# Self-attention, then a gated sum of 1x1, 3x3 and 5x5 sign convolutions

A Trainium2 kernel in Tile, and a series of changes to it. Each change is traced through the code, then its result is given.

Two 64-channel images share the 128 partitions as a pair, and the kernel walks blocks of 512 queries over all pairs. In each block TensorE makes scores, ScalarE exponentiates them into `e` tiles, and TensorE accumulates values into two `acc` banks while sums of exponentials give the denominators. `plan` hangs further work on numbered steps of the block: convolutions of the signs of earlier blocks, loads and means of the next pair, and the unary attention term. Tiles come from pools with a fixed number of slots per tag (two for `m` in `ps_m`, one per tag in `fp`), and generated semaphores order readers and writers. An epilogue finishes the last block and the gate, and `fit` counts denominators within `LOW` and `HIGH` to choose whether a guarded second path runs.

## The inputs

The reference program's inputs, by name, type and shape:

~~~text
x: float32 [8, 64, 64, 64]
L0_conv_wq: float32 [64, 64]
L0_conv_bq: float32 [64]
L0_conv_wk: float32 [64, 64]
L0_conv_bk: float32 [64]
L0_conv_wv: float32 [64, 64]
L0_conv_bv: float32 [64]
L1_conv_move1: float32 [1, 64, 1, 1]
L1_conv_w1: float32 [64, 64, 1, 1]
L1_conv_cb1: float32 [64]
L1_conv_gamma1: float32 [64]
L1_conv_beta1: float32 [64]
L1_conv_rm1: float32 [64]
L1_conv_rv1: float32 [64]
L1_conv_move3: float32 [1, 64, 1, 1]
L1_conv_w3: float32 [64, 64, 3, 3]
L1_conv_cb3: float32 [64]
L1_conv_gamma3: float32 [64]
L1_conv_beta3: float32 [64]
L1_conv_rm3: float32 [64]
L1_conv_rv3: float32 [64]
L1_conv_move5: float32 [1, 64, 1, 1]
L1_conv_w5: float32 [64, 64, 5, 5]
L1_conv_cb5: float32 [64]
L1_conv_gamma5: float32 [64]
L1_conv_beta5: float32 [64]
L1_conv_rm5: float32 [64]
L1_conv_rv5: float32 [64]
L1_conv_gw: float32 [64, 16]
L1_conv_gb: float32 [64]
~~~

## The kernel

This version passes the check below. Parts that the changes do not touch are left out, as marked.

~~~python
from contextlib import ExitStack
import concourse.bass as bass
import concourse.tile as tile
from concourse import mybir
from concourse._compat import with_exitstack
from concourse.masks import make_identity
F32 = mybir.dt.float32
BF16 = mybir.dt.bfloat16
I32 = mybir.dt.int32
AF = mybir.ActivationFunctionType
ALU = mybir.AluOpType
AX = mybir.AxisListType
PSUM = bass.MemoryType.PSUM
P = 128
C = 64
HH = 64
N = HH * HH
KS = (1, 3, 5)
QB = 512
NQ = N // QB
NK = N // P
ROWS = QB // HH
SPLIT = [slice(0, 224), slice(224, QB)]
H = C
BN_EPS = 1e-5
TAPS = [[(r, c) for r in range(k) for c in range(k)] for k in KS]
FIRST = [0, 1, 10, 35]
DRAM_TILES = (5, 11, 17, 23)
L0 = 40
PARTS = ((slice(0, 384), 1), (slice(384, QB), 4))
LOW, HIGH = 1e-20, 1e20
W_PO = P + 2
@with_exitstack
def conv_seq_kernel(ctx, tc, x, wqv, wk, wv, w1, w3, w5, wtap, gw, out):
    nc = tc.nc
    n_pairs = x.shape[0] * x.shape[1] // P
    xf = x.rearrange("b c h w -> (b c) (h w)")
    of = out.rearrange("b c h w -> (b c) (h w)")
    img = [slice(0, C), slice(C, P)]
    cp = ctx.enter_context(tc.tile_pool(name="const", bufs=1))
    xp = ctx.enter_context(tc.tile_pool(name="xp", bufs=2))
    bp = ctx.enter_context(tc.tile_pool(name="blocks", bufs=10))
    ep = ctx.enter_context(tc.tile_pool(name="ep", bufs=5))
    fp = ctx.enter_context(tc.tile_pool(name="fp", bufs=1))
    sm = ctx.enter_context(tc.tile_pool(name="small", bufs=2))
    dp = ctx.enter_context(tc.tile_pool(name="dram", bufs=2, space=bass.MemoryType.DRAM))
    ps_s = ctx.enter_context(tc.tile_pool(name="ps_s", bufs=2, space=PSUM))
    ps_a = ctx.enter_context(tc.tile_pool(name="ps_a", bufs=1, space=PSUM))
    ps_m = ctx.enter_context(tc.tile_pool(name="ps_m", bufs=2, space=PSUM))
    def m_tile(name):
        return ps_m.tile([P, QB], F32, tag="m", name=name)
    def x_tile(name):
        return xp.tile([P, N], F32, tag="x", name=f"x_{name}")
    def load_x(name, rows, queues=(nc.sync,)):
        xt = x_tile(name)
        for c in range(4):
# ... lines 57 to 59 left out
    wqv_s = cp.tile([P, P + 21], F32, tag="wqv", name="wqv_s")
    wq_s, vec = wqv_s[:, 0:P], wqv_s[:, P:]
    wk_s = cp.tile([P, P], F32, tag="wk", name="wk_s")
    wv_s = cp.tile([P, P], F32, tag="wv", name="wv_s")
    gw_s = cp.tile([P, P], F32, tag="gw", name="gw_s")
    w_all = xp.tile([P, 35 * C], F32, tag="x", name="w_all")
    w_tap = xp.tile([P, FIRST[3], C], F32, tag="v", name="w_tap")
# ... lines 67 to 84 left out
    ones = cp.tile([P, P], F32, tag="ones", name="ones")
    nc.vector.memset(ones, 1.0)
    ident = cp.tile([P, P], F32, tag="ident", name="ident")
    make_identity(nc, ident)
    wu = cp.tile([P, P], F32, tag="wu", name="wu")
    nc.gpsimd.memset(wu, 0.0)
    rec = cp.tile([P, 8], F32, tag="rec", name="rec")
    fit = cp.tile([P, 2, n_pairs * (NQ + 1) + 1], F32, tag="fit", name="fit")
    lim = cp.tile([P, 3], F32, tag="lim", name="lim")
    nc.vector.memset(lim[:, 0:1], -LOW)
    nc.vector.memset(lim[:, 1:2], HIGH)
    wt = cp.tile([P, FIRST[3], C], BF16, tag="wt", name="wt")
    wc = {
        k: cp.tile([P, k + 3, k * C], BF16, tag=f"wc{k}", name=f"wc{k}") for k in KS[1:]
# ... lines 99 to 101 left out
    sy = [[]] + [
        [
            cp.tile([P, HH + k - 1, HH + k - 1], BF16, tag=f"s{k}", name=f"s{k}")
# ... lines 105 to 112 left out
    mm = cp.tile([P, P], F32, tag="mm", name="mm")
    kb = cp.tile([P, 1], F32, tag="kb", name="kb")
    bv2 = cp.tile([P, 1], F32, tag="bv2", name="bv2")
    ngb = cp.tile([P, 1], F32, tag="ngb", name="ngb")
    inv = cp.tile([P, 3], F32, tag="inv", name="inv")
# ... lines 118 to 135 left out
    sf = cp.tile([P, 3], F32, tag="sf", name="sf")
    nm = cp.tile([P, 3], F32, tag="nm", name="nm")
# ... lines 138 to 147 left out
    scale = cp.tile([P, 3], F32, tag="scale", name="scale")
    frac = cp.tile([P, 3], F32, tag="frac", name="frac")
    sh3 = cp.tile([P, 3], F32, tag="sh3", name="sh3")
    shift = cp.tile([P, 1], F32, tag="shift", name="shift")
    def norms():
        nc.vector.reciprocal(inv, inv)
        nc.vector.tensor_tensor(inv, inv, gamma, ALU.mult)
# ... lines 155 to 161 left out
    diag = cp.tile([C, 3, C], F32, tag="diag", name="diag")
    nmb = cp.tile([P, 3, C], F32, tag="nmb", name="nmb")
    def mean_rows():
        for n in range(3):
            nc.vector.tensor_scalar(diag[:, n, :], ident[0:C, 0:C], nm[0:C, n : n + 1], None, ALU.mult)
    def mean_rows_out():
        pm = m_tile("nmb_p")
        nc.tensor.matmul(
            pm[:, 0 : 3 * C], ones[0:C, :], diag.rearrange("p n c -> p (n c)"), start=True, stop=True
        )
        nc.vector.tensor_copy(nmb, pm[:, 0 : 3 * C].rearrange("p (n c) -> p n c", c=C))
    def centre(n):
        ws = w_tap[:, FIRST[n] : FIRST[n + 1], :]
        nc.vector.tensor_tensor(
            ws, ws, nmb[:, n : n + 1, :].broadcast_to([P, len(TAPS[n]), C]), ALU.add
        )
    def weight_signs(n):
        nc.scalar.activation(
            wt[:, FIRST[n] : FIRST[n + 1], :], w_tap[:, FIRST[n] : FIRST[n + 1], :], AF.Sign
        )
    def tap_row(k, r):
        at = FIRST[k // 2] + k * r
        return wt[:, at : at + k, :].rearrange("p k c -> p (k c)")
    def weight_combinations(k):
        tt, ts, stt = nc.vector.tensor_tensor, nc.vector.tensor_scalar, nc.vector.scalar_tensor_tensor
        w, g = wc[k], [tap_row(k, r) for r in range(k)]
        e, o = (w[:, k + 1 + i, :] for i in range(2))
        def ones_():
            tt(e, g[0], g[2], ALU.add)
            if k == 5:
                tt(e, e, g[4], ALU.add)
                tt(o, g[1], g[3], ALU.add)
            tt(w[:, 0, :], e, o if k == 5 else g[1], ALU.add)
            tt(w[:, 1, :], e, o if k == 5 else g[1], ALU.subtract)
            if k == 5:
                ts(w[:, 0:2, :], w[:, 0:2, :], 5.0, None, ALU.mult)
        def twos(i, g):
            stt(e, g[k - 1], 4.0, g[k - 3], ALU.mult, ALU.add)
            if k == 5:
                stt(e, e, 4.0, g[0], ALU.mult, ALU.add)
                stt(o, g[3], 4.0, g[1], ALU.mult, ALU.add)
            for f in (2.0, -2.0):
                stt(w[:, i, :], o if k == 5 else g[1], f, e, ALU.mult, ALU.add)
                i += 1
        def ends():
            ts(e, g[0], 15.0 if k == 5 else 1.0, None, ALU.mult)
            ts(o, g[k - 1], -15.0 if k == 5 else 4.0, None, ALU.mult)
        steps = [ones_, lambda: twos(2, g)]
        if k == 5:
            steps.append(lambda: twos(4, g[::-1]))
        return steps + [ends]
    class Pair:
        def __init__(self, name, xt):
            self.name, self.x = name, xt
            self.dma = nc.sync.dma_start
            self.xs = sm.tile([P, 8], F32, tag="xs", name=f"xs_{name}")
# ... lines 218 to 220 left out
        def tile(self, pool, tag, i, shape=(P, QB), dtype=F32):
            return pool.tile(list(shape), dtype, tag=tag, name=f"{tag}_{self.name}_{i}")
        def mean_part(self, c, cols, scalar=False):
            if scalar:
                junk = sm.tile([P, N // 4], BF16, tag="cl", name=f"mean_{self.name}_{c}")
                nc.scalar.activation(
                    junk[:, 0 : cols.stop - cols.start],
                    self.x[:, cols],
                    AF.Identity,
                    accum_out=self.xs[:, c : c + 1],
                )
            else:
                nc.vector.tensor_reduce(self.xs[:, c : c + 1], self.x[:, cols], AX.X, ALU.add)
        def mean_sum(self, parts=4):
            self.xm = self.tile(sm, "xm", 0, (P, 1))
            nc.vector.tensor_reduce(self.xm, self.xs[:, 0:parts], AX.X, ALU.add)
# ... lines 237 to 242 left out
        def mean_scores_out(self):
            self.mx = self.tile(sm, "mx", 0, (P, 1))
            nc.vector.tensor_scalar(self.mx, self.pm[:, 0:1], 1.0 / N, None, ALU.mult)
        def minus_mean_scores(self):
            self.nmx = self.tile(sm, "nmx", 0, (P, 1))
            nc.vector.tensor_scalar(self.nmx, self.pm[:, 0:1], -1.0 / N, None, ALU.mult)
        def value_tiles(self):
            self.v = self.tile(xp, "v", 0, (P, NK, P))
            wx = self.wx = self.tile(sm, "wx", 0, (P, C + 2))
            for b in range(2):
                nc.vector.tensor_copy(wx[img[b], 0:C], wv_s[img[b], img[b]])
        def value_weights(self, tiles=True):
            if tiles:
                self.value_tiles()
            else:
                nc.vector.tensor_scalar(
                    self.wx[:, C + 1 : C + 2], self.pm[:, 0:1], -1.0 / (8 * N), None, ALU.mult
                )
            nc.vector.tensor_tensor(self.wx[:, C : C + 1], self.mx, kb, ALU.add)
        def early_queries(self, qb):
            q = self.q[qb] = self.tile(sm, "q", qb)
# ... lines 264 to 282 left out
        def early_columns(self, i0):
            if i0 == 0:
                self.add = self.tile(sm, "add", 0, (P, 2, 4, 2))
# ... lines 286 to 300 left out
        def early_exponentials(self, ps, j):
            e = ep.tile([P, 2, QB], F32, tag="e", name=f"e_{self.name}_e{j}")
# ... lines 303 to 307 left out
        def early_unary(self):
            self.eu = self.tile(sm, "eu", 0, (P, 2, NK))
            nc.scalar.activation(self.eu[:, :, 0:4], self.add[:, :, :, 0], AF.Exp)
        def mean_to_queries(self, qb):
            q = self.q[qb]
            nc.vector.tensor_scalar(q, q, self.mx, None, ALU.subtract)
        def values(self, g, unary=True):
# ... lines 315 to 327 left out
            if unary and g == 0:
                self.eu = self.tile(sm, "eu", 0, (P, 2, NK))
# ... lines 330 to 333 left out
        def unary_part(self, g):
            t = self.tile(sm, "cl", g)
# ... lines 336 to 344 left out
            else:
                if g == 1:
                    old, self.vu = self.vu, self.tile(fp, "vu", 0)
                else:
                    old = self.vu
                nc.vector.tensor_tensor(self.vu, old, t, ALU.add)
        def unary_sum(self):
            for w in (2 * P, P):
                nc.vector.tensor_tensor(
                    self.vu[:, 0:w], self.vu[:, 0:w], self.vu[:, w : 2 * w], ALU.add
                )
            nc.vector.tensor_reduce(self.vu[:, P : P + 2], self.eu, AX.X, ALU.add)
        def unary_end(self):
            self.po = misc_banks(f"po_{self.name}")
            for h in range(2):
                for b in range(2):
                    nc.tensor.matmul(
                        self.po[h][img[b], 0:W_PO], ones[img[h], 0:C], self.vu[img[h], 0:W_PO], start=True, stop=True
                    )
        def unary_out(self):
            po, junk = self.po, self.tile(sm, "cl", "o")[:, 0:P]
            su, raw, s2 = (self.tile(sm, n, 0, (P, w)) for n, w in (("su", 1), ("raw", 2), ("s2", 2)))
            for h in range(2):
                nc.vector.scalar_tensor_tensor(
                    junk, po[h][:, 0:P], 1.0, ident, ALU.mult, ALU.mult, accum_out=raw[:, h : h + 1]
                )
            nc.vector.tensor_copy(s2, po[0][:, P:W_PO])
            nc.vector.tensor_tensor(s2, s2, po[1][:, P:W_PO], ALU.add)
            for b in range(2):
                nc.vector.reciprocal(su[img[b]], s2[img[b], b : b + 1])
            self.su, self.ou = su, self.tile(sm, "ou", 0, (P, 1))
            nc.vector.scalar_tensor_tensor(self.ou, raw[:, 0:1], su, bv2, ALU.mult, ALU.add)
            nc.vector.scalar_tensor_tensor(self.ou, raw[:, 1:2], su, self.ou, ALU.mult, ALU.add)
        def check_unary(self, side):
            self.check(self.su, n_pairs * NQ + int(self.name), (side,))
        def shifted_unary(self):
            u = self.tile(sm, "u", 0, (P, 1))
            nc.vector.tensor_tensor(u, self.mx, kb, ALU.add)
            for b in range(2):
                nc.vector.tensor_scalar(wu[img[b], img[b]], ones[img[b], 0:C], u[img[b]], None, ALU.mult)
            us = self.tile(sm, "us", 0, (P, NQ))
            ux = self.tile(sm, "ux", 0, (P, NQ))
            um = self.tile(sm, "um", 0, (P, NQ))
            def logits(nb, again):
                pu = m_tile(f"pu_{self.name}_{nb}_{again}")
                nc.tensor.matmul(pu, wu, self.x[:, bass.ts(nb, QB)], start=True, stop=True)
                return pu
            for nb in range(NQ):
                nc.vector.tensor_reduce(um[:, nb : nb + 1], logits(nb, 0), AX.X, ALU.max)
            top = self.tile(sm, "top", 0, (P, 1))
            nc.vector.tensor_reduce(top, um, AX.X, ALU.max, negate=True)
            for nb in range(NQ):
                one = slice(nb, nb + 1)
                eu = self.tile(sm, "cl", f"e{nb}")
                nc.scalar.activation(eu, logits(nb, 1), AF.Exp, bias=top, accum_out=us[:, one])
                nc.vector.scalar_tensor_tensor(
                    eu, eu, 1.0, self.x[:, bass.ts(nb, QB)], ALU.mult, ALU.mult, accum_out=ux[:, one]
                )
            su = self.tile(sm, "su", 1, (P, 1))
            xu = self.tile(sm, "xu", 0, (P, 1))
            nc.vector.tensor_reduce(su, us, AX.X, ALU.add)
            nc.vector.tensor_reduce(xu, ux, AX.X, ALU.add)
            nc.vector.reciprocal(su, su)
            nc.vector.tensor_tensor(xu, xu, su, ALU.mult)
            po = m_tile(f"pw_{self.name}")
            nc.tensor.matmul(po[:, 0:1], wv_s, xu, start=True, stop=True)
            self.ou = self.tile(sm, "ou", 0, (P, 1))
            nc.vector.tensor_tensor(self.ou, po[:, 0:1], bv2, ALU.add)
        def check(self, r, i, sides=(0, 1)):
            w = r.shape[-1]
            for side in sides:
                if w <= 8:
                    junk = self.tile(sm, "ck", f"{i}_{side}", (P, 8), BF16)
                else:
                    junk = self.tile(fp, "rc", f"ck_{i}_{side}", dtype=BF16)
                nc.scalar.activation(
                    junk[:, 0:w],
                    r,
                    AF.Sign,
                    bias=lim[:, side : side + 1],
                    scale=1.0 - 2.0 * side,
                    accum_out=fit[:, side, i : i + 1],
                )
        def query_tiles(self, qb, two=None):
            self.pq = (two or misc_banks)(f"pq_{self.name}_{qb}")
# ... lines 430 to 437 left out
        def queries_out(self, qb):
            q = self.q[qb] = self.tile(sm, "q", qb)
            nc.vector.tensor_scalar(q[img[0]], self.pq[0][img[0]], self.mx[img[0]], None, ALU.subtract)
            nc.scalar.activation(q[img[1]], self.pq[1][img[1]], AF.Identity, bias=self.nmx[img[1]])
        def copy_x(self, qb, row):
            self.xc = self.tile(fp, "xc", qb, (P, SPLIT[1].stop - SPLIT[1].start))
# ... lines 444 to 456 left out
        def split_queries_out(self, qb):
            q = self.q[qb] = self.tile(sm, "q", qb)
# ... lines 459 to 461 left out
        def scores(self, qb, j, neg=None, part=(slice(0, QB), 1), exp=True):
# ... lines 463 to 465 left out
            ps = ps_s.tile([P, 2, QB], F32, tag="s", name=f"ps_{name}")
# ... lines 467 to 481 left out
            e = ep.tile([P, 2, QB], F32, tag="e", name=f"e_{name}")[:, :, 0 : n * w]
            nc.scalar.activation(e, ps[:, :, 0 : n * w], AF.Exp, scale=1.0 / 8.0)
            return e
        def weighted(self, qb, j, e, part=(slice(0, QB), 1)):
            cols, n = part
            w = cols.stop - cols.start
            if j == 0:
                self.acc[qb] = acc_banks(f"acc_{self.name}_{qb}_{cols.start}")
            for t in range(n * j, n * j + n):
                at = (t - n * j) * w
                for b in range(2):
                    for h in range(2):
                        nc.tensor.matmul(
                            self.acc[qb][h][img[b], 0:w],
                            self.v[img[h], t, img[b]],
                            e[img[h], b, at : at + w],
                            start=(t == 0),
                            stop=(t == NK - 1),
                        )
        def summed(self, qb, j, e, dram=False, begin=nc.vector):
# ... lines 502 to 505 left out
            elif j == 1:
                self.es[qb] = self.tile(sm, "es", qb, (P, 2, QB))[:, :, 0 : e.shape[-1]]
# ... lines 508 to 510 left out
        def weighted_out(self, qb, cols=slice(0, QB)):
            acc, w = self.acc.pop(qb), cols.stop - cols.start
            if cols.start == 0:
                self.o[qb] = [self.tile(fp, f"o{h}", qb) for h in range(2)]
            nc.scalar.copy(self.o[qb][0][:, cols], acc[0][:, 0:w])
            nc.vector.tensor_copy(self.o[qb][1][:, cols], acc[1][:, 0:w])
        def add_in_dram(self, qb, e, first=False):
            if first:
                self.sent = self.tile(dp, "es", qb, (4, 32, 4, QB // 2))
# ... lines 520 to 525 left out
        def send(self, qb):
            self.add_in_dram(qb, self.es.pop(qb))
        def gather(self, qb):
            self.parts = self.tile(ep, "e", f"parts_{qb}", (P, 4, QB // 2))
# ... lines 530 to 534 left out
        def fold_first(self, qb):
            two = [self.parts[:, 2 * i : 2 * i + 2, :] for i in range(2)]
            nc.vector.tensor_tensor(two[0], two[0], two[1], ALU.add)
            self.rc = self.tile(fp, "rc", qb, (P, QB // 2))
# ... lines 539 to 549 left out
        def spread(self, qb):
            rows = self.tile(dp, "rc", qb, (4, QB // 2))
            nc.sync.dma_start(out=rows, in_=self.rc[0:P:32, :])
            self.r[qb] = self.tile(fp, "r", qb)
            for b in range(2):
# ... lines 555 to 557 left out
                )
        def fold_parts(self, qb, w, n):
            es = self.es[qb]
            while n > 1:
                n //= 2
                nc.vector.tensor_tensor(
                    es[:, :, 0 : n * w], es[:, :, 0 : n * w], es[:, :, n * w : 2 * n * w], ALU.add
                )
        def sums_wide(self, qb, part=(slice(0, QB), 1), more=None):
            cols, n = part
            w = cols.stop - cols.start
            sums = m_tile(f"su_{self.name}_{qb}_{cols.start}")
            es = self.es.pop(qb)
            data = [es[:, :, i * w : (i + 1) * w] for i in range(n if more is None else 1)]
            if more is not None:
                data = [more[:, :, i * w : (i + 1) * w] for i in range(n)] + data
            for i, e in enumerate(data):
                for b in range(2):
                    nc.tensor.matmul(
                        sums[img[b], 0:w],
                        ones[:, 0:C],
                        e[:, b, :],
                        start=(i == 0),
                        stop=(i == len(data) - 1),
                    )
            self.sums_p = sums, cols.start
        def reciprocals_wide(self, qb, cols):
            if cols.start == 0:
                self.r[qb] = self.tile(fp, "r", qb)
            for a in range(cols.start, cols.stop, P):
                c = slice(a, min(a + P, cols.stop))
                sums, at = self.sums_p
                nc.vector.reciprocal(self.r[qb][:, c], sums[:, c.start - at : c.stop - at])
        def added(self, qb, cols=slice(0, QB)):
            if cols.start == 0:
                self.x2[qb] = self.tile(bp, "x2", qb)
            o = self.o[qb]
            nc.vector.tensor_tensor(self.x2[qb][:, cols], o[0][:, cols], o[1][:, cols], ALU.add)
        def finish(self, qb, cols=slice(0, QB)):
            x2 = self.x2[qb][:, cols]
            nc.vector.tensor_tensor(x2, x2, self.r[qb][:, cols], ALU.mult)
            nc.vector.scalar_tensor_tensor(
                x2, x2, self.ou, self.x[:, bass.ts(qb, QB)][:, cols], ALU.add, ALU.add
            )
        def added_out(self, qb, cols):
            acc, w = self.acc.pop(qb), cols.stop - cols.start
            o = self.o[qb][0][:, cols]
            nc.scalar.copy(o, acc[0][:, 0:w])
            nc.vector.tensor_tensor(self.x2[qb][:, cols], o, acc[1][:, 0:w], ALU.add)
        def check_block(self, qb, side):
            self.check(rec, int(self.name) * NQ + qb, (side,))
        def join_blocks(self):
            y = [self.tile(sm, "cl", f"j{p}", (P, 2 * QB), BF16) for p in (P, C)]
            self.joint = y, self.tile(sm, "es", "j", (P, 2 * QB))
# ... lines 612 to 615 left out
        def signs(self, qb, r0=0, r1=ROWS, copy=None):
            if qb not in self.y1:
                self.y1[qb] = [
                    sm.tile([p, QB], BF16, tag=f"y{p}", bufs=4, name=f"y{p}_{self.name}_{qb}")
# ... lines 620 to 623 left out
            (copy or self.dma)(out=y[1][img[0], cols], in_=y[0][img[1], cols])
        def signs_wide(self, qb, n, r0=0, r1=ROWS, copies=()):
            pad, w = pads[n], HH + KS[n] - 1
            rows = slice(qb * ROWS + r0 + pad, qb * ROWS + r1 + pad)
            nc.scalar.activation(
                sy[n][0][:, rows, pad : pad + HH],
                self.x2[qb][:, r0 * HH : r1 * HH].rearrange("p (h w) -> p h w", w=HH),
                AF.Sign,
                bias=move[:, n : n + 1],
            )
            if copies is not None:
                self.copy_signs(qb, n, r0, r1, copies or (self.dma,) * 2)
        def begin_lines(self):
            t, at, self.lines = self.tile(fp, "vu", "lines", (P, 2 * QB), BF16), 0, []
# ... lines 638 to 641 left out
            for n in (1, 2):
                nc.vector.memset(self.lines[n][:, -pads[n] :, :], 0.0)
        def row_sums(self, n, y0, y1):
            pad, out = pads[n], self.lines[n][:, y0 + pads[n] - L0 : y1 + pads[n] - L0, :]
            nr = y1 - y0
            if n == 0:
                at = y0 % ROWS * HH
                src = self.y1[y0 // ROWS][0][:, at : at + nr * HH].rearrange("p (h w) -> p h w", w=HH)
            else:
                src = sy[n][0][:, y0 + pad : y1 + pad, :]
            with nc.allow_low_precision(reason="sums of 64 signs"):
                nc.vector.tensor_reduce(out[:, :, pad], src[:, :, pad : pad + HH], AX.X, ALU.add)
            for d in range(1, pad + 1):
                if d == 1:
                    old = out[:, :, pad : pad + 1].broadcast_to([P, nr, 2])
                else:
                    old = out[:, :, pad - d + 1 : pad + d : 2 * d - 2]
                nc.vector.tensor_tensor(
                    out[:, :, pad - d : pad + d + 1 : 2 * d],
                    old,
                    src[:, :, pad + d - 1 : pad + HH - d + 1 : HH + 1 - 2 * d],
                    ALU.subtract,
                )
# ... lines 665 to 678 left out
        def gate_lines_out(self):
            n_rows = N // HH - L0
            self.gl = self.tile(sm, "mx", "gl", (P, 1))
            z = self.zl[:, 0 : 3 * n_rows].rearrange("p (k r) -> p k r", k=3)
            junk = self.tile(fp, "xc", "gl", (P, 3, n_rows))
            nc.vector.scalar_tensor_tensor(
                junk, z, 1.0, scale.unsqueeze(2).broadcast_to([P, 3, n_rows]), ALU.mult, ALU.mult, accum_out=self.gl
            )
        def copy_tile(self):
            self.sc = self.tile(xp, "v", "sc", (P, W5, W5), BF16)
            self.sc3 = self.tile(xp, "x", "sc3", (P, W3, W3), BF16)
            for t, w, pad in ((self.sc, W5, 2), (self.sc3, W3, 1)):
                for r in (0, w - pad):
                    nc.vector.memset(t[:, r : r + pad, :], 0.0)
        def copy_signs(self, qb, n, r0, r1, copies):
            rows = slice(qb * ROWS + r0 + pads[n], qb * ROWS + r1 + pads[n])
            for b in range(2):
# ... lines 696 to 698 left out
        def combine(self, k, y, d, f, t):
# ... lines 700 to 705 left out
            def one(i, r):
                return f[:, i, :, r * w : r * w + w]
            def ends(f):
                return t[:, 2 * k + 2 : 2 * k + 6, :].rearrange("p (q f) w -> p q (f w)", f=2)
            def plus_minus(i, a, by, b):
                for r in range(2):
                    out, op = t[:, i + 2 * r : i + 2 * r + 2, :], (ALU.add, ALU.subtract)[r]
# ... lines 713 to 718 left out
                def differences():
                    tt(d, y[:, 0:10, :], y[:, 2:12, :], ALU.subtract)
                    nc.vector.tensor_scalar(d4, d, 4.0, None, ALU.mult)
# ... lines 722 to 750 left out
        def rows5(self, qb):
            y = sy[2][0][:, qb * ROWS : qb * ROWS + 12, :]
            d = [self.tile(fp, f"o{i}", f"d{qb}", (P, 10, W5), BF16) for i in range(2)]
            f = self.tile(fp, "r", f"f{qb}", (P, 4, 2, 2 * W5), BF16)
            self.t5 = self.tile(fp, "t5", qb, (P, 16, W5), BF16)
            self.steps5 = self.combine(5, y, d, f, self.t5)
        def rows3(self, qb):
            y = sy[1][0][:, qb * ROWS : qb * ROWS + 10, :]
            rows = self.tile(fp, "o0", f"d3_{qb}", (P, 14, W3), BF16)
            f = rows[:, 10:14, :].rearrange("p (q f) w -> p q (f w)", q=2).unsqueeze(1)
            d, self.t3 = rows[:, 0:10, :], self.tile(fp, "t3", qb, (P, 12, W3), BF16)
# ... lines 762 to 766 left out
        def row_copies(self, k):
            if k == 5:
                ec = self.tile(fp, "ec", 0, (P, 4 * W5 + 12 * W3), BF16)
# ... lines 770 to 796 left out
        def sum_tile(self, qb):
            return bp.tile([P, QB], F32, tag="sb", bufs=9, name=f"sb_{self.name}_{qb}")
        def gap_column(self):
            if self.gap is None:
                self.gap, self.n_gaps = self.tile(sm, "gap", 0, (P, 2 * NQ)), 0
            self.n_gaps += 1
            return self.gap[:, self.n_gaps - 1 : self.n_gaps]
        def begin_rows(self, qb):
            self.s[qb] = self.sum_tile(qb)
            nc.scalar.activation(self.s[qb], self.z1, AF.Identity, bias=shift, scale=scale[:, 0:1])
        def hold(self, z, i, n, by, vector=False):
            if self.t is None:
                tile_ = self.tile(fp, "pt", 0, (P, 14, 2 * HH))
# ... lines 810 to 816 left out
        def join(self, z, i, n):
            out = self.t[:, i : i + n, :].rearrange("p n w -> p (n w)")
            nc.vector.scalar_tensor_tensor(out, z, frac[:, 1:2], out, ALU.mult, ALU.add)
        def sums_of_pairs(self):
            t = self.t.rearrange("p (k s) (q w) -> p k s q w", s=2, w=HH)
            for r, op in enumerate((ALU.add, ALU.subtract)):
                nc.vector.tensor_tensor(
                    self.pairs[:, :, :, r, :], t[:, 0:3, 0], t[:, 0:3, 1], op
                )
        def odd_powers(self):
            for n, by in ((1, 2.0), (2, 0.5)):
                d = self.pairs[:, n, :, 1, :]
# ... lines 829 to 844 left out
        def rows(self, qb):
            return qb * ROWS, ROWS, self.y1[qb]
        def joint_rows(self, r0, r1):
            y = [t[:, r0 * HH : r1 * HH] for t in self.joint[0]]
            return N // HH - 2 * ROWS + r0, r1 - r0, y
# ... lines 850 to 864 left out
        def convs_out(self, rows, z, n):
# ... lines 866 to 876 left out
            for h in range(len(z[n])):
# ... lines 878 to 880 left out
                )
        def last_rows(self, halves, z1, z3, z5):
            w = halves[0][1] * HH
            into = {0: z1, 1: z3, 2: z5}
            def sums(h):
                qb, at = divmod(halves[h][0] * HH, QB)
                if qb not in self.s:
                    self.s[qb] = self.sum_tile(qb)
                return self.s[qb][:, at : at + w]
            def tap(n, i):
                r, c = TAPS[n][i]
                for h, b in ((0, 0), (1, 1), (0, 1), (1, 0)):
                    own = sy[n][0] if h == b else (self.sc3, self.sc)[n - 1]
                    nc.tensor.matmul(
                        into[n][h][img[b], :].rearrange("p (h w) -> p h w", w=HH),
                        wt[img[h], FIRST[n] + i, :],
                        own[img[h], bass.ds(halves[h][0] + r, halves[h][1]), c : c + HH],
                        start=(i == 0),
                        stop=(i == len(TAPS[n]) - 1),
                    )
            def one():
                for h in range(2):
                    for b in range(2):
                        self.conv_tap(halves[h], [[z1[h]]], b, 0, 0, 0, True, True)
            def out1(h):
                nc.scalar.activation(sums(h), z1[h], AF.Identity, bias=shift, scale=scale[:, 0:1])
            def add(n, h, by=None):
                s = sums(h)
                by = scale[:, n : n + 1] if by is None else by
                nc.vector.scalar_tensor_tensor(s, into[n][h], by, s, ALU.mult, ALU.add)
            three, five = ([lambda n=n, i=i: tap(n, i) for i in range(len(TAPS[n]))] for n in (1, 2))
            return one, three, five, out1, add
        def gate_mean(self):
            self.ga, self.gl = self.tile(sm, "ga", 0, (P, 1)), None
# ... lines 915 to 919 left out
        def gate_logits(self):
            self.pg = m_tile(f"pg_{self.name}")
            cols = [self.ga] + ([] if self.gl is None else [self.gl])
            for i, col in enumerate(cols):
                for b in range(2):
                    nc.tensor.matmul(
                        self.pg[img[b], 0:1],
                        gw_s[img[b], img[b]],
                        col[img[b]],
                        start=(i == 0),
                        stop=(i == len(cols) - 1),
                    )
        def gate(self):
            self.gate_logits()
            self.gate_out()
        def gate_out(self):
            self.gt = self.tile(sm, "gt", 0, (P, 1))
            nc.scalar.activation(self.gt, self.pg[:, 0:1], AF.Exp, bias=ngb, scale=-1.0 / N)
            nc.vector.tensor_scalar(self.gt, self.gt, 1.0, None, ALU.add)
            nc.vector.reciprocal(self.gt, self.gt)
        def store(self, qb, rows, parts=1):
            s, x2, w = self.s.pop(qb), self.x2.pop(qb), QB // parts
            for i in range(parts):
                c = bass.ts(i, w)
                nc.vector.scalar_tensor_tensor(s[:, c], s[:, c], self.gt, x2[:, c], ALU.mult, ALU.add)
                self.dma(out=of[rows, qb * QB + i * w : qb * QB + (i + 1) * w], in_=s[:, c])
    def mix(q, c, one=None, two=None):
        seqs = {}
        for b in range(2):
            own, copy = [], []
            if q is not None:
                own += ["q", None, None, None]
            if c is not None:
                t1, t3, t5 = [[(n, i) for i in range(KS[n] ** 2)] for n in range(3)]
                half0, half1 = (own, copy) if b == 0 else (copy, own)
                n0 = (35 + len(own)) // 2 - 10 - len(half0)
# ... lines 956 to 999 left out
            def products(k, *names):
                return [((k, n), i, 0.25) for n in names for i in range(k)]
# ... lines 1002 to 1052 left out
    def one_bank(name):
        return [m_tile(name)]
    def banks(pool, tag):
        def two(name):
            t = pool.tile([P, 2, QB], F32, tag=tag, name=name)
            return [t[:, 0, :], t[:, 1, :]]
# ... lines 1059 to 1061 left out
    def score_tiles(name):
        return [ps_s.tile([P, 2, QB], F32, tag="s", name=f"{name}_{h}")[:, 0, :] for h in range(2)]
    def acc_banks(name):
        return [ps_a.tile([P, QB], F32, tag=f"acc{h}", name=f"{name}_{h}") for h in range(2)]
    def misc_banks(name):
        return [m_tile(f"{name}_{h}") for h in range(2)]
    def rows_of(pr):
        return slice(pr * P, (pr + 1) * P)
    def attend(pairs, early):
        pending = None
        n_blocks = n_pairs * NQ
        def block(g):
            return pairs[g // NQ], g % NQ
        def rows(g):
            return pairs[g // NQ], pairs[g // NQ].rows(g % NQ)
        def plan(g):
            at = {}
            def put(i, f, *a):
                at.setdefault(i, []).append((f, a))
            pr, qb = divmod(g, NQ)
            def nx():
                return pairs[pr + 1]
            if g >= 1:
# ... lines 1085 to 1087 left out
                put(0, p.gather, b)
            def both():
                q = block(g + 1) if g + 1 < n_blocks else None
                mix_rows(q, rows(g - 3) if g >= 3 else None)
            if g >= 1:
                put(0, both)
            if qb == 4 and pr + 1 < n_pairs:
                put(1, lambda: nx().mean_scores())
                put(1, lambda: nx().mean_scores_out())
                put(1, lambda: nx().minus_mean_scores())
                put(2, lambda: nx().value_weights())
            if qb == 0 and pr >= 1 or g == 1:
                put(2 if pr else 3, pairs[g // NQ].unary_end)
                put(2 if pr else 3, pairs[g // NQ].unary_out)
                for side in range(2):
                    put(5 + side, pairs[g // NQ].check_unary, side)
            if g == 1:
                put(5, mean_rows_out)
            if g >= 3:
                p3, b3 = block(g - 3)
                put(1, p3.begin_rows, b3)
                put(2, p3.sums_of_pairs)
                put(3, p3.odd_powers)
                put(3, p3.end_products, b3)
                put(4, p3.add_pair, b3, 0)
                put(8, p3.add_pair, b3, 1)
                put(9, p3.add_pair, b3, 2)
            if g >= 1:
                put(5, p.fold_first, b)
# ... lines 1117 to 1149 left out
            if g == 0:
# ... lines 1151 to 1154 left out
                put(31, pairs[0].unary_sum)
                for i, n in enumerate((2, 1, 0)):
                    put(8 + 8 * i, weight_mean, n)
                    put(12 + 8 * i, weight_scale, n)
                put(28, mean_rows)
            if g == 1:
                for i, n in enumerate((2, 1, 0)):
                    put(7 + 3 * i, centre, n)
                    put(8 + 3 * i, weight_signs, n)
                for i, f in enumerate(weight_combinations(5) + weight_combinations(3)):
                    put(17 + 2 * i, f)
            if g == 2:
                put(10, norms)
            if pr + 1 < n_pairs:
                if qb == 2:
                    def begin():
                        pairs[pr + 1] = Pair(str(pr + 1), x_tile(str(pr + 1)))
                    def load(cols):
                        nc.sync.dma_start(out=nx().x[:, cols], in_=xf[rows_of(pr + 1), cols])
                    put(1, begin)
                    for c in range(8):
                        put(9 + 2 * c, load, bass.ts(c, N // 8))
                if qb == 3:
                    for c in range(8):
                        cols = slice(c * QB, (c + 1) * QB)
                        put(14 + 2 * c, lambda c=c, cols=cols: nx().mean_part(c, cols, True))
                    put(30, lambda: nx().mean_sum(8))
                if qb >= 4:
                    for h in range(2):
                        i = 2 * (qb - 4) + h
                        put(14 + 8 * h, lambda i=i: nx().values(i))
                        put(17 + 8 * h, lambda i=i: nx().unary_part(i))
                    if qb == NQ - 1:
                        put(28, lambda: nx().unary_sum())
            if g == n_blocks - 1:
                put(1, pairs[-1].join_blocks)
            return at
        def plan_last():
# ... lines 1193 to 1195 left out
            def put(i, f, *a):
                at.setdefault(i, []).append((f, a))
            p, b = pairs[-1], NQ - 1
            cols = first[0]
            r1 = cols.stop // HH
            put(6, p.row_sums, 0, L0, 48)
            for i, n in enumerate((2, 1, 0)):
                put(22 + i, p.row_sums, n, 48, 56)
            put(18, p.gate_mean)
            put(NK, p.weighted_out, b, cols)
            put(NK + 1, p.added, b, cols)
            put(NK + 1, p.sums_wide, b, first)
            put(NK + 1, p.reciprocals_wide, b, cols)
            put(NK + 2, p.finish, b, cols)
            put(NK + 3, lambda: p.check(p.r[b][:, cols], n_blocks - 1))
            put(NK + 4, p.signs_wide, b, 2, 0, r1)
            put(NK + 5, p.signs_wide, b, 1, 0, r1)
            put(NK + 6, p.signs, b, 0, r1)
            return at
        for g in range(n_blocks):
            pr, qb = divmod(g, NQ)
            last = g == n_blocks - 1
            at = plan_last() if last else plan(g)
            p = pairs[pr]
            parts = PARTS if last else ((slice(0, QB), 1),)
            steps = [(part, j) for part in parts for j in range(NK // part[1])]
            for i, (part, j) in enumerate(steps):
# ... lines 1223 to 1233 left out
        p, b = pairs[-1], NQ - 1
        def run(rounds):
            for f in rounds:
                f()
        part = PARTS[1]
        cols = part[0]
        r0, r1 = cols.start // HH, ROWS
        y0, y1 = N // HH - ROWS + r0, N // HH
        rows_p = rows_of(n_pairs - 1)
        z3, z5 = [], score_banks(f"z{p.name}_5")
        z1 = []
        halves = p.rows(NQ - 3), p.joint_rows(0, ROWS)
        one, three, five, out1, add = p.last_rows(halves, z1, z3, z5)
        run(five[0:2])
        p.fold_parts(b, cols.stop - cols.start, part[1])
        p.sums_wide(b, part, pending[1][2])
        for n in (2, 1):
            p.row_sums(n, N // HH - ROWS, y0)
        p.reciprocals_wide(b, cols)
        pending[0].weighted(*pending[1], pending[2])
        z1 += score_banks(f"z{p.name}_1")
        one()
        p.added_out(b, cols)
        for side in range(2):
            p.check(p.r[b][:, cols], n_pairs * (NQ + 1), (side,))
        p.finish(b, cols)
        p.row_sums(0, N // HH - ROWS, y0)
        z3 += acc_banks(f"z{p.name}_3")
        run(five[2:4])
        run(three)
        nb_ = sm.tile([P, 1], F32, tag="nb", name="nb")
        nc.vector.tensor_reduce(nb_, fit, AX.XY, ALU.add)
        nc.vector.tensor_scalar(nb_, nb_, n_pairs * (16.0 * NQ + 2.0) - 16.0 + 2 * QB, None, ALU.is_equal)
        p.signs_wide(b, 2, r0, r1, None)
        p.row_sums(2, y0, y1)
        p.signs_wide(b, 1, r0, r1, None)
        p.row_sums(1, y0, y1)
        p.signs(b, r0, r1, nc.gpsimd.tensor_copy)
        p.row_sums(0, y0, y1)
        for n in (2, 1):
            p.copy_signs(b, n, r0, r1, (nc.gpsimd.tensor_copy,) * 2)
        p.gate_lines()
        out1(0)
# ... lines 1277 to 1279 left out
        run(five[4:6])
        p.gate_logits()
        pb = m_tile("pb")
        nc.tensor.matmul(pb[:, 0:1], ones, nb_, start=True, stop=True)
        run(five[6:])
        add(1, 1)
        good = sm.tile([P, 1], I32, tag="good", name="good")
        nc.vector.tensor_copy(good, pb[:, 0:1])
        p.gate_out()
        by = sm.tile([P, 1], F32, tag="nb", name="by")
        nc.vector.tensor_tensor(by, scale[:, 2:3], p.gt, ALU.mult)
        for i in range(NQ - 3):
            p.store(i, rows_p, parts=2 if i == 0 else 1)
        for h in range(2):
            add(2, h)
            p.store(NQ - 3 + h, rows_p)
        w = QB // 2
        _, z3 = (ps_s.tile([P, 2, QB], F32, tag="s", name=f"z{p.name}_{n}") for n in ("none", "7_3"))
        z1, z5 = m_tile(f"z{p.name}_7_1"), acc_banks(f"z{p.name}_7_5")
        for i in range(2):
            p.conv_tap(p.joint_rows(ROWS, 2 * ROWS), [[z1]], i, 0, 0, 0, True, True)
        halves = [p.joint_rows(ROWS + h * ROWS // 2, ROWS + (h + 1) * ROWS // 2) for h in range(2)]
        _, three, five, _, add = p.last_rows(halves, None, [z3[:, h, 0:w] for h in range(2)], [z[:, 0:w] for z in z5])
        run(three)
        run(five)
# ... lines 1305 to 1349 left out
    with tc.If(n_good < P):
        neg = fp.tile([P, QB], F32, tag="t5", name="neg")
        nc.vector.memset(neg, 0.0)
        with tc.For_i(0, n_pairs * P, P) as row:
# ... lines 1354 to 1366 left out
            for qb in range(NQ):
                mix((p, qb), None)
                for h in range(QB // P):
                    part = sm.tile([P, 2, NQ], F32, tag="part", name=f"part_{qb}_{h}")
                    for kb_ in range(NQ):
                        ps = ps_s.tile([P, 2, QB], F32, tag="s", name=f"px_{qb}_{h}_{kb_}")
# ... lines 1373 to 1381 left out
                    nm = sm.tile([P, 2], F32, tag="nmx", name=f"nmx_{qb}_{h}")
# ... lines 1383 to 1411 left out
def kernel(**inputs):
# ... lines 1413 to 1421 left out
    def conv(name):
        return np.asarray(inputs["L1_conv_" + name])
# ... lines 1424 to 1451 left out
    args = [
        nc.dram_tensor(n, a.shape, mybir.dt.from_np(a.dtype), kind="ExternalInput").ap()
        for n, a in arrays.items()
    ]
    res = nc.dram_tensor("out", arrays["in_x"].shape, F32, kind="ExternalOutput").ap()
# ... lines 1457 to 1461 left out
~~~

## The check

Each version is built for the chip and then run in the instruction-level simulator with its race detector on. The run must end, and the outputs must be finite and agree with the reference within bounds. A version can fail by a data race (a PSUM bank conflict among them), a semaphore race, a deadlock, NaN or inf, wrong values, a read of memory that it has not written, or a refusal by the build. The simulator fills memory that was never written with NaN and refuses most reads of bytes that still belong to an earlier tile. Tile gives a tile its slot at its first write; tiles of one tag take their slots in the order in which the code first writes them, while other ready work may be reordered; a deadlock over slots is found when the kernel is built.

## Change 1, to the kernel above

~~~diff
--- before.py
+++ after.py
@@ -372,11 +372,10 @@
             nc.vector.tensor_tensor(s2, s2, po[1][:, P:W_PO], ALU.add)
             for b in range(2):
                 nc.vector.reciprocal(su[img[b]], s2[img[b], b : b + 1])
-            self.su, self.ou = su, self.tile(sm, "ou", 0, (P, 1))
+            self.check(su, n_pairs * NQ + int(self.name))
+            self.ou = self.tile(sm, "ou", 0, (P, 1))
             nc.vector.scalar_tensor_tensor(self.ou, raw[:, 0:1], su, bv2, ALU.mult, ALU.add)
             nc.vector.scalar_tensor_tensor(self.ou, raw[:, 1:2], su, self.ou, ALU.mult, ALU.add)
-        def check_unary(self, side):
-            self.check(self.su, n_pairs * NQ + int(self.name), (side,))
         def shifted_unary(self):
             u = self.tile(sm, "u", 0, (P, 1))
             nc.vector.tensor_tensor(u, self.mx, kb, ALU.add)
@@ -1099,8 +1098,6 @@
             if qb == 0 and pr >= 1 or g == 1:
                 put(2 if pr else 3, pairs[g // NQ].unary_end)
                 put(2 if pr else 3, pairs[g // NQ].unary_out)
-                for side in range(2):
-                    put(5 + side, pairs[g // NQ].check_unary, side)
             if g == 1:
                 put(5, mean_rows_out)
             if g >= 3:
~~~

The change removes `check_unary` and its two scheduled steps, and has `unary_out` check both sides of `su` right after the reciprocals. Two things are to be checked: whether both halves of `su` are written before `check` reads them, and whether each pair's column of `fit` is still written for both sides before the reduction into `nb_`.

`su` is one `(P, 1)` tile. The loop runs `nc.vector.reciprocal(su[img[b]], s2[img[b], b : b + 1])` on partitions 0 to 63 and then on 64 to 127, and `self.check(su, ...)` stands after it. Both of its ScalarE activations read all 128 partitions, so each depends on both vector writes, and generated semaphores hold ScalarE until they are done. The later vector instructions only read `su`, so nothing waits in a circle.

`check` defaults to `sides=(0, 1)`, so one call writes `fit[:, 0, i : i + 1]` and `fit[:, 1, i : i + 1]` with `i = n_pairs * NQ + int(self.name)`, the same columns that the two `check_unary` steps wrote. `unary_out` is put once per pair: at `g == 1` for pair 0, and at `qb == 0` for each later pair. `tensor_reduce(nb_, fit, AX.XY, ALU.add)` comes after the block loop and depends on all of these writes. Width 1 times two sides gives the 2 per pair in `n_pairs * (16.0 * NQ + 2.0)`. Each `ck` tile is released by its own activation.

Verdict: it passes the check.

Result: the version passed the check.

## Change 2, to the kernel above

This one passes the check and is taken as given; a later change starts from it.

~~~diff
--- before.py
+++ after.py
@@ -25,7 +25,10 @@
 BN_EPS = 1e-5
 TAPS = [[(r, c) for r in range(k) for c in range(k)] for k in KS]
 FIRST = [0, 1, 10, 35]
+WEIGHT_PARTS = [(2, 10, 17), (2, 17, 23), (2, 23, 29), (2, 29, 35), (1, 1, 6), (1, 6, 10), (0, 0, 1)]
 DRAM_TILES = (5, 11, 17, 23)
+MEAN_STEPS = (5, 6, 7, 12, 13, 22, 24, 26)
+LOAD_FIRST = (9, 16, 17, 19, 21, 23, 25, 25)
 L0 = 40
 PARTS = ((slice(0, 384), 1), (slice(384, QB), 4))
 LOW, HIGH = 1e-20, 1e20
@@ -170,15 +173,11 @@
             pm[:, 0 : 3 * C], ones[0:C, :], diag.rearrange("p n c -> p (n c)"), start=True, stop=True
         )
         nc.vector.tensor_copy(nmb, pm[:, 0 : 3 * C].rearrange("p (n c) -> p n c", c=C))
-    def centre(n):
-        ws = w_tap[:, FIRST[n] : FIRST[n + 1], :]
-        nc.vector.tensor_tensor(
-            ws, ws, nmb[:, n : n + 1, :].broadcast_to([P, len(TAPS[n]), C]), ALU.add
-        )
-    def weight_signs(n):
-        nc.scalar.activation(
-            wt[:, FIRST[n] : FIRST[n + 1], :], w_tap[:, FIRST[n] : FIRST[n + 1], :], AF.Sign
-        )
+    def centre(n, t0, t1):
+        ws = w_tap[:, t0:t1, :]
+        nc.vector.tensor_tensor(ws, ws, nmb[:, n : n + 1, :].broadcast_to([P, t1 - t0, C]), ALU.add)
+    def weight_signs(t0, t1):
+        nc.scalar.activation(wt[:, t0:t1, :], w_tap[:, t0:t1, :], AF.Sign)
     def tap_row(k, r):
         at = FIRST[k // 2] + k * r
         return wt[:, at : at + k, :].rearrange("p k c -> p (k c)")
@@ -943,6 +942,8 @@
                 c = bass.ts(i, w)
                 nc.vector.scalar_tensor_tensor(s[:, c], s[:, c], self.gt, x2[:, c], ALU.mult, ALU.add)
                 self.dma(out=of[rows, qb * QB + i * w : qb * QB + (i + 1) * w], in_=s[:, c])
+        def gated(self, qb):
+            nc.vector.scalar_tensor_tensor(self.s[qb], self.s[qb], self.gt, self.x2[qb], ALU.mult, ALU.add)
     def mix(q, c, one=None, two=None):
         seqs = {}
         for b in range(2):
@@ -1107,7 +1108,7 @@
                 p3, b3 = block(g - 3)
                 put(1, p3.begin_rows, b3)
                 put(2, p3.sums_of_pairs)
-                put(3, p3.odd_powers)
+                put(3 if qb else 4, p3.odd_powers)
                 put(3, p3.end_products, b3)
                 put(4, p3.add_pair, b3, 0)
                 put(8, p3.add_pair, b3, 1)
@@ -1158,13 +1159,13 @@
                     put(12 + 8 * i, weight_scale, n)
                 put(28, mean_rows)
             if g == 1:
-                for i, n in enumerate((2, 1, 0)):
-                    put(7 + 3 * i, centre, n)
-                    put(8 + 3 * i, weight_signs, n)
+                for i, (n, t0, t1) in enumerate(WEIGHT_PARTS):
+                    put(7 + i, centre, n, t0, t1)
+                    put(8 + i, weight_signs, t0, t1)
                 for i, f in enumerate(weight_combinations(5) + weight_combinations(3)):
                     put(17 + 2 * i, f)
             if g == 2:
-                put(10, norms)
+                put(2, norms)
             if pr + 1 < n_pairs:
                 if qb == 2:
                     def begin():
@@ -1173,11 +1174,11 @@
                         nc.sync.dma_start(out=nx().x[:, cols], in_=xf[rows_of(pr + 1), cols])
                     put(1, begin)
                     for c in range(8):
-                        put(9 + 2 * c, load, bass.ts(c, N // 8))
+                        put(9 + 2 * c if pr else LOAD_FIRST[c], load, bass.ts(c, N // 8))
                 if qb == 3:
                     for c in range(8):
                         cols = slice(c * QB, (c + 1) * QB)
-                        put(14 + 2 * c, lambda c=c, cols=cols: nx().mean_part(c, cols, True))
+                        put(MEAN_STEPS[c], lambda c=c, cols=cols: nx().mean_part(c, cols, True))
                     put(30, lambda: nx().mean_sum(8))
                 if qb >= 4:
                     for h in range(2):
@@ -1261,9 +1262,10 @@
         z3 += acc_banks(f"z{p.name}_3")
         run(five[2:4])
         run(three)
-        nb_ = sm.tile([P, 1], F32, tag="nb", name="nb")
-        nc.vector.tensor_reduce(nb_, fit, AX.XY, ALU.add)
-        nc.vector.tensor_scalar(nb_, nb_, n_pairs * (16.0 * NQ + 2.0) - 16.0 + 2 * QB, None, ALU.is_equal)
+        nb_ = sm.tile([P, 2], F32, tag="s2", name="nb")
+        nc.vector.tensor_reduce(nb_[:, 0:1], fit, AX.XY, ALU.add)
+        nc.vector.tensor_scalar(nb_[:, 0:1], nb_[:, 0:1], n_pairs * (16.0 * NQ + 2.0) - 16.0 + 2 * QB, None, ALU.is_equal)
+        nc.gpsimd.tensor_copy(nb_[img[0], 1:2], nb_[img[1], 0:1])
         p.signs_wide(b, 2, r0, r1, None)
         p.row_sums(2, y0, y1)
         p.signs_wide(b, 1, r0, r1, None)
@@ -1280,19 +1282,24 @@
         run(five[4:6])
         p.gate_logits()
         pb = m_tile("pb")
-        nc.tensor.matmul(pb[:, 0:1], ones, nb_, start=True, stop=True)
+        for h in range(2):
+            nc.tensor.matmul(
+                pb[img[0], 0:1], ones[img[0], 0:C], nb_[img[0], h : h + 1], start=(h == 0), stop=(h == 1)
+            )
         run(five[6:])
         add(1, 1)
         good = sm.tile([P, 1], I32, tag="good", name="good")
-        nc.vector.tensor_copy(good, pb[:, 0:1])
+        nc.vector.tensor_copy(good[img[0]], pb[img[0], 0:1])
         p.gate_out()
         by = sm.tile([P, 1], F32, tag="nb", name="by")
         nc.vector.tensor_tensor(by, scale[:, 2:3], p.gt, ALU.mult)
         for i in range(NQ - 3):
-            p.store(i, rows_p, parts=2 if i == 0 else 1)
+            p.store(i, rows_p)
         for h in range(2):
-            add(2, h)
-            p.store(NQ - 3 + h, rows_p)
+            p.gated(NQ - 3 + h)
+        for h in range(2):
+            add(2, h, by)
+            nc.sync.dma_start(out=of[rows_p, bass.ts(NQ - 3 + h, QB)], in_=p.s[NQ - 3 + h])
         w = QB // 2
         _, z3 = (ps_s.tile([P, 2, QB], F32, tag="s", name=f"z{p.name}_{n}") for n in ("none", "7_3"))
         z1, z5 = m_tile(f"z{p.name}_7_1"), acc_banks(f"z{p.name}_7_5")
~~~

## Change 3, on top of change 1

~~~diff
--- before.py
+++ after.py
@@ -355,27 +355,25 @@
                 )
             nc.vector.tensor_reduce(self.vu[:, P : P + 2], self.eu, AX.X, ALU.add)
         def unary_end(self):
-            self.po = misc_banks(f"po_{self.name}")
+            self.po = m_tile(f"po_{self.name}")[:, 0 : 2 * W_PO].rearrange("p (h w) -> p h w", h=2)
             for h in range(2):
                 for b in range(2):
                     nc.tensor.matmul(
-                        self.po[h][img[b], 0:W_PO], ones[img[h], 0:C], self.vu[img[h], 0:W_PO], start=True, stop=True
+                        self.po[img[b], h, :], ones[img[h], 0:C], self.vu[img[h], 0:W_PO], start=True, stop=True
                     )
         def unary_out(self):
-            po, junk = self.po, self.tile(sm, "cl", "o")[:, 0:P]
-            su, raw, s2 = (self.tile(sm, n, 0, (P, w)) for n, w in (("su", 1), ("raw", 2), ("s2", 2)))
-            for h in range(2):
-                nc.vector.scalar_tensor_tensor(
-                    junk, po[h][:, 0:P], 1.0, ident, ALU.mult, ALU.mult, accum_out=raw[:, h : h + 1]
-                )
-            nc.vector.tensor_copy(s2, po[0][:, P:W_PO])
-            nc.vector.tensor_tensor(s2, s2, po[1][:, P:W_PO], ALU.add)
+            po = self.po
+            su, raw = (self.tile(sm, n, 0, (P, 1)) for n in ("su", "raw"))
             for b in range(2):
-                nc.vector.reciprocal(su[img[b]], s2[img[b], b : b + 1])
+                nc.vector.tensor_reduce(su[img[b]], po[img[b], :, P + b], AX.X, ALU.add)
+            nc.vector.reciprocal(su, su)
             self.check(su, n_pairs * NQ + int(self.name))
+            junk = self.tile(sm, "cl", "o")[:, 0 : 2 * P].rearrange("p (h w) -> p h w", h=2)
+            nc.vector.scalar_tensor_tensor(
+                junk, po[:, :, 0:P], 1.0, ident.unsqueeze(1).broadcast_to([P, 2, P]), ALU.mult, ALU.mult, accum_out=raw
+            )
             self.ou = self.tile(sm, "ou", 0, (P, 1))
-            nc.vector.scalar_tensor_tensor(self.ou, raw[:, 0:1], su, bv2, ALU.mult, ALU.add)
-            nc.vector.scalar_tensor_tensor(self.ou, raw[:, 1:2], su, self.ou, ALU.mult, ALU.add)
+            nc.vector.scalar_tensor_tensor(self.ou, raw, su, bv2, ALU.mult, ALU.add)
         def shifted_unary(self):
             u = self.tile(sm, "u", 0, (P, 1))
             nc.vector.tensor_tensor(u, self.mx, kb, ALU.add)
@@ -1096,8 +1094,8 @@
                 put(1, lambda: nx().minus_mean_scores())
                 put(2, lambda: nx().value_weights())
             if qb == 0 and pr >= 1 or g == 1:
-                put(2 if pr else 3, pairs[g // NQ].unary_end)
-                put(2 if pr else 3, pairs[g // NQ].unary_out)
+                put(1 if pr else 3, pairs[g // NQ].unary_end)
+                put(1 if pr else 3, pairs[g // NQ].unary_out)
             if g == 1:
                 put(5, mean_rows_out)
             if g >= 3:
~~~

The change puts both halves of `po` in one bank, reduces them with fewer vector instructions, and runs `unary_end` and `unary_out` a step earlier for later pairs. Two things are to be checked: whether both `h` regions of `po` keep their sums through four matmuls with `start=True`, and whether the `m` slot taken at step 1 is released by work that does not wait on it.

`po` is now one `m_tile`, a single bank, with `h` 0 in columns 0 to 129 and `h` 1 in columns 130 to 259. `start=True` clears written-bits and not data, so the flags alone would leave both regions intact. The loop issues (h, b) as (0,0), (0,1), (1,0), (1,1). The stationary operand `ones[img[h], 0:C]` starts at partition 0 for the first matmul and at 64 for the third, so they run in different row tiles. Both write `po[img[0]]`, partitions 0 to 63 of that bank.

Their columns are disjoint, their input `vu` is finished before the first, and both sit on TensorE, so program order is all that lies between them. The Trainium skill's page "PSUM — Partial Sum Buffer" states that different row tiles of one tiling mode may not write one bank and quadrant at once, and that four or more columns raise a collision. Here there are 130. Pair 0 meets it at `g == 1`, step 3.

The `m` slot is freed by the vector reads of `unary_out`, put directly after `unary_end` and waiting on no later tile. The slot is sound; the unordered writes are a race.

Verdict: it fails with a data race.

Result: the version failed with a data race.

~~~text
PsumBankConflict: PSUM bank conflict (core 0): PE WRITE(po_0_919) and the earlier PE WRITE(po_0_919) both use PSUM bank 6, partitions 0-31, and nothing orders them: the earlier instruction is PE instruction #456 and engine PE is only synchronized with PE instructions through #443. PSUM collision: two Tensor Engine matmuls from different row tiles (stationary operands at SBUF partitions 0 and 64, tiling mode 64x64) write the same PSUM bank quadrant (partitions 0-63 and 0-63) without ordering. The PE array runs different row tiles of one tiling mode concurrently; on trn2 this is NRT error 1004 (PSUM_COLLISION) at 4 or more fp32 columns per matmul and silently wrong sums at 1-2 columns. Order the two with a semaphore wait, or put them on different banks. (neuron-cc's scheduler fences such pairs, in a pass concourse does not run; Tile serializes the accesses to each PSUM bank.)
[cut]
~~~

## Change 4, to the kernel above

~~~diff
--- before.py
+++ after.py
@@ -1240,26 +1240,22 @@
         r0, r1 = cols.start // HH, ROWS
         y0, y1 = N // HH - ROWS + r0, N // HH
         rows_p = rows_of(n_pairs - 1)
-        z3, z5 = [], score_banks(f"z{p.name}_5")
-        z1 = []
+        p.sums_wide(b, part, pending[1][2])
+        p.row_sums(1, N // HH - ROWS, y0)
+        p.row_sums(0, N // HH - ROWS, y0)
+        p.reciprocals_wide(b, cols)
+        pending[0].weighted(*pending[1], pending[2])
+        z1, z5 = score_banks(f"z{p.name}_1"), score_banks(f"z{p.name}_5")
+        z3 = []
         halves = p.rows(NQ - 3), p.joint_rows(0, ROWS)
         one, three, five, out1, add = p.last_rows(halves, z1, z3, z5)
-        run(five[0:2])
-        p.fold_parts(b, cols.stop - cols.start, part[1])
-        p.sums_wide(b, part, pending[1][2])
-        for n in (2, 1):
-            p.row_sums(n, N // HH - ROWS, y0)
-        p.reciprocals_wide(b, cols)
-        pending[0].weighted(*pending[1], pending[2])
-        z1 += score_banks(f"z{p.name}_1")
         one()
         p.added_out(b, cols)
         for side in range(2):
             p.check(p.r[b][:, cols], n_pairs * (NQ + 1), (side,))
         p.finish(b, cols)
-        p.row_sums(0, N // HH - ROWS, y0)
         z3 += acc_banks(f"z{p.name}_3")
-        run(five[2:4])
+        run(five[0:2])
         run(three)
         nb_ = sm.tile([P, 1], F32, tag="nb", name="nb")
         nc.vector.tensor_reduce(nb_, fit, AX.XY, ALU.add)
~~~

The change reorders the start of the epilogue, drops `fold_parts`, `row_sums` for 2 over the last block's first rows and `run(five[2:4])`, and moves `run(five[0:2])` after `finish`. Two things are to be checked: whether `sums_wide` counts every slice of `es` in the denominators, and whether each tap of `five` is accumulated into `z5` exactly once.

`PARTS[1]` has 128 columns and `n` = 4, so `self.es[b]` holds four 128-column slices. With `more` given, `n if more is None else 1` is 1, and `sums_wide` reads only slice 0 of `es`. `fold_parts` was what added slices 1 to 3 into it, so those exponentials leave the denominators. For `five`, the runs that remain are `[0:2]`, `[4:6]` and `[6:]`; taps 2 and 3 never reach `z5`. Both faults change values only, so at most the comparison after the run could show them.

The run stops earlier, in `self.lines`. That is a `vu` tile of `fp`, one slot, over the bytes of the pair's own `self.vu`. `row_sums` writes line row `y + pads[n] - L0`. With `r0` = 6 and `y0` = 62, the printed calls for size 5 cover rows 48 to 55 and 62 to 63. The dropped call covered 56 to 61, line rows 18 to 23. `p.gate_lines()` serves `n_rows` = 24 output rows per size, and a size-5 row needs two rows on either side. It reads bytes that still belong to the old `vu`.

Verdict: it reads memory that it has not written, or goes out of bounds.

Result: the version read memory that it had not written, or went out of bounds.

~~~text
RuntimeError: Attempt to read data for sbuf tensor vu_3_lines_19674 (id: 1804) accessed memory that's potentially conflicting with
  - vu_3_0_13401 (line 222, id: 1251)
~~~

## Change 5, on top of change 2

~~~diff
--- before.py
+++ after.py
@@ -565,28 +565,33 @@
         def sums_wide(self, qb, part=(slice(0, QB), 1), more=None):
             cols, n = part
             w = cols.stop - cols.start
-            sums = m_tile(f"su_{self.name}_{qb}_{cols.start}")
+            sums = misc_banks(f"su_{self.name}_{qb}_{cols.start}")
             es = self.es.pop(qb)
             data = [es[:, :, i * w : (i + 1) * w] for i in range(n if more is None else 1)]
             if more is not None:
                 data = [more[:, :, i * w : (i + 1) * w] for i in range(n)] + data
             for i, e in enumerate(data):
                 for b in range(2):
-                    nc.tensor.matmul(
-                        sums[img[b], 0:w],
-                        ones[:, 0:C],
-                        e[:, b, :],
-                        start=(i == 0),
-                        stop=(i == len(data) - 1),
-                    )
+                    for h in range(2):
+                        nc.tensor.matmul(
+                            sums[h][img[b], 0:w],
+                            ones[img[h], 0:C],
+                            e[img[h], b, :],
+                            start=(i == 0),
+                            stop=(i == len(data) - 1),
+                        )
             self.sums_p = sums, cols.start
         def reciprocals_wide(self, qb, cols):
             if cols.start == 0:
                 self.r[qb] = self.tile(fp, "r", qb)
+            sums, at = self.sums_p
+            both = slice(cols.start - at, cols.stop - at)
+            r = self.r[qb][:, cols]
+            nc.vector.tensor_copy(r, sums[0][:, both])
+            nc.vector.tensor_tensor(r, r, sums[1][:, both], ALU.add)
             for a in range(cols.start, cols.stop, P):
                 c = slice(a, min(a + P, cols.stop))
-                sums, at = self.sums_p
-                nc.vector.reciprocal(self.r[qb][:, c], sums[:, c.start - at : c.stop - at])
+                nc.vector.reciprocal(self.r[qb][:, c], self.r[qb][:, c])
         def added(self, qb, cols=slice(0, QB)):
             if cols.start == 0:
                 self.x2[qb] = self.tile(bp, "x2", qb)
~~~

The change splits the contraction in `sums_wide` into two partition halves held in two banks, which `reciprocals_wide` adds into `r` before inverting in place. Two things are to be checked: whether two `m` slots can be free at each call of `sums_wide` without waiting on later work, and whether `r` holds the full denominator for every column in `cols` before its reciprocal.

`ps_m` has two slots, and `misc_banks` takes both. The first call is `put(NK + 1, p.sums_wide, b, first)`, step 33 of the last block. `reciprocals_wide` follows at the same step, and its `tensor_copy` and `tensor_tensor` are the last readers of the two tiles. The printed convolution steps of a block end at `put(9, p3.add_pair, b3, 2)`, and with no block `g + 1` the query argument in `both` is `None`. The epilogue's call comes before `gate_logits`, `pb` and the `_7_1` tile, and after the first two sums have been read. Each slot is therefore waited for on earlier work.

For every slice, the matmuls put partition half `h` into bank `h` and image `b` into rows `img[b]`; each group opens at `i == 0` and closes at the last slice, and two row tiles never share a bank. `at` equals `cols.start`, so `both` is 0 to 384 and then 0 to 128, all of `cols`. `tensor_copy` puts half 0 into `r`, `tensor_tensor` adds half 1 with one PSUM operand, and the reciprocals depend on that full `r`.

Verdict: it passes the check.

Result: the version passed the check.

## Change 6, on top of change 1

~~~diff
--- before.py
+++ after.py
@@ -355,27 +355,19 @@
                 )
             nc.vector.tensor_reduce(self.vu[:, P : P + 2], self.eu, AX.X, ALU.add)
         def unary_end(self):
-            self.po = misc_banks(f"po_{self.name}")
-            for h in range(2):
-                for b in range(2):
-                    nc.tensor.matmul(
-                        self.po[h][img[b], 0:W_PO], ones[img[h], 0:C], self.vu[img[h], 0:W_PO], start=True, stop=True
-                    )
+            self.po = m_tile(f"po_{self.name}")
+            nc.tensor.matmul(self.po[:, 0 : P + 2], ones, self.vu[:, 0 : P + 2], start=True, stop=True)
         def unary_out(self):
-            po, junk = self.po, self.tile(sm, "cl", "o")[:, 0:P]
-            su, raw, s2 = (self.tile(sm, n, 0, (P, w)) for n, w in (("su", 1), ("raw", 2), ("s2", 2)))
-            for h in range(2):
-                nc.vector.scalar_tensor_tensor(
-                    junk, po[h][:, 0:P], 1.0, ident, ALU.mult, ALU.mult, accum_out=raw[:, h : h + 1]
-                )
-            nc.vector.tensor_copy(s2, po[0][:, P:W_PO])
-            nc.vector.tensor_tensor(s2, s2, po[1][:, P:W_PO], ALU.add)
+            po = self.po
+            su, raw = (self.tile(sm, n, 0, (P, 1)) for n in ("su", "raw"))
             for b in range(2):
-                nc.vector.reciprocal(su[img[b]], s2[img[b], b : b + 1])
+                nc.vector.reciprocal(su[img[b]], po[img[b], P + b : P + b + 1])
             self.check(su, n_pairs * NQ + int(self.name))
+            nc.vector.scalar_tensor_tensor(
+                self.tile(sm, "cl", "o")[:, 0:P], po[:, 0:P], 1.0, ident, ALU.mult, ALU.mult, accum_out=raw
+            )
             self.ou = self.tile(sm, "ou", 0, (P, 1))
-            nc.vector.scalar_tensor_tensor(self.ou, raw[:, 0:1], su, bv2, ALU.mult, ALU.add)
-            nc.vector.scalar_tensor_tensor(self.ou, raw[:, 1:2], su, self.ou, ALU.mult, ALU.add)
+            nc.vector.scalar_tensor_tensor(self.ou, raw, su, bv2, ALU.mult, ALU.add)
         def shifted_unary(self):
             u = self.tile(sm, "u", 0, (P, 1))
             nc.vector.tensor_tensor(u, self.mx, kb, ALU.add)
~~~

The change replaces the four matmuls of `unary_end` with one over all partitions into a single `po`, from which `unary_out` takes the reciprocals and one diagonal sum. Two things are to be checked: whether each row of `po` holds the sum over both halves of `vu` that `raw` requires, and whether `su` takes its own image's denominator from column `P + b`.

The version it starts from contracted partitions 0 to 63 of `vu` into `po[0]` and 64 to 127 into `po[1]`, and formed `ou` as `raw[:, 0:1] * su + bv2` plus `raw[:, 1:2] * su`. The new matmul has the whole 128 by 128 `ones` as its stationary operand, so every row of `po` holds each column summed over all 128 partitions, the sum of the two old banks. Multiplying by `ident` leaves `po[p, p]`, and `accum_out=raw` is the old `raw` pair added together. `raw * su + bv2` is the same value. The matmul is alone in its tile, opens and closes its own group, and writes 130 of 512 columns.

`tensor_reduce(self.vu[:, P : P + 2], self.eu, AX.X, ALU.add)` leaves each partition's sum of image `b`'s exponentials in column `P + b`. After the matmul that column is the total in every row. The reciprocal on `img[b]` reads `po[img[b], P + b : P + b + 1]`, the entry that `s2[img[b], b : b + 1]` supplied. Both halves of `su` are written before `check` and `ou` read it, and `po` takes one `m` slot where two were taken.

Verdict: it passes the check.

Result: the version passed the check.

## Change 7, to the kernel above

~~~diff
--- before.py
+++ after.py
@@ -1277,11 +1277,11 @@
         out1(1)
         add(1, 0)
         p.gate_lines_out()
-        run(five[4:6])
+        run(five[2:4])
         p.gate_logits()
         pb = m_tile("pb")
         nc.tensor.matmul(pb[:, 0:1], ones, nb_, start=True, stop=True)
-        run(five[6:])
+        run(five[4:])
         add(1, 1)
         good = sm.tile([P, 1], I32, tag="good", name="good")
         nc.vector.tensor_copy(good, pb[:, 0:1])
~~~

The change makes the two later epilogue runs cover `five[2:4]` and `five[4:]`, where they covered `five[4:6]` and `five[6:]`. Two things are to be checked: whether each tap of `five` is accumulated into `z5` exactly once over the whole epilogue, and whether the accumulation in `z5` stays intact across the `gate_logits` and `pb` matmuls until `add(2, h)` reads it.

`five` has 25 entries, one per tap of `TAPS[2]`. Above the edited lines the epilogue already executes `run(five[0:2])` and, after `finish`, `run(five[2:4])`. The edited lines execute `run(five[2:4])` again and then `run(five[4:])`. Taps 0, 1 and 4 to 24 run once, while taps 2 and 3 run twice, making 27 passes. `tap` sets `start=(i == 0)`, so the repeated matmuls clear nothing and add onto the sums already in `z5`.

`pg` and `pb` are `m_tile` tiles of `ps_m`, while `z5` comes from `score_banks`. A `start` in one bank clears only that bank's bits, so the accumulation passes those matmuls untouched, and tap 24 is issued before `add(2, h)` reads it. What it keeps includes the duplicates.

`halves` are rows 40 to 47 and 48 to 55 of the last pair. At each output there, 2 × 64 of the 1600 products of signs count twice. `add(2, h)` scales that into `s`, and `store` gates it and writes it out. No memory rule is broken; those 16 rows of two images are wrong.

Verdict: it gives wrong values.

Result: the version gave wrong values.

~~~text
output 0 (8, 64, 64, 64): relative error 4.169e-02 (under 2e-2 is asked for); farthest at (6, 18, 45, 5): -4.2039408683776855 for -2.886742353439331
~~~
